# A change to a kernel

A Trainium2 kernel in Tile. Each change is traced through the code before it is run; then its result is given, and at the end why.

## The inputs

From the reference program:

~~~python
kernel_name = 'mk_pixart_seq_d2_seqx_r4_3214d6'
~~~

The reference program's inputs, by name, type and shape:

~~~text
x: float32 [32, 128, 256]
cond_1024: float32 [32, 256]
ctx_1024: float32 [32, 128, 256]
mask_BxS2_bf0: bool [32, 128]
L0_xcond_ada_w: float32 [256, 1536]
L0_xcond_ada_b: float32 [1536]
L0_xcond_qkv_w: float32 [256, 768]
L0_xcond_qkv_b: float32 [768]
L0_xcond_sa_proj_w: float32 [256, 256]
L0_xcond_sa_proj_b: float32 [256]
L0_xcond_q_w: float32 [256, 256]
L0_xcond_q_b: float32 [256]
L0_xcond_kv_w: float32 [256, 512]
L0_xcond_kv_b: float32 [512]
L0_xcond_ca_proj_w: float32 [256, 256]
L0_xcond_ca_proj_b: float32 [256]
L0_xcond_fc1_w: float32 [256, 1024]
L0_xcond_fc1_b: float32 [1024]
L0_xcond_fc2_w: float32 [1024, 256]
L0_xcond_fc2_b: float32 [256]
L1_xcond_ln1_w: float32 [512, 256]
L1_xcond_ln1_b: float32 [512]
L1_xcond_ln2_w: float32 [512, 256]
L1_xcond_ln2_b: float32 [512]
L1_xcond_ln3_w: float32 [512, 256]
L1_xcond_ln3_b: float32 [512]
L1_xcond_qkv_w: float32 [768, 256]
L1_xcond_sa_out_w: float32 [256, 256]
L1_xcond_q_w: float32 [256, 256]
L1_xcond_k_w: float32 [256, 256]
L1_xcond_v_w: float32 [256, 256]
L1_xcond_ca_out_w: float32 [256, 256]
L1_xcond_ffn_w1: float32 [1024, 256]
L1_xcond_ffn_b1: float32 [1024]
L1_xcond_ffn_w2: float32 [256, 1024]
L1_xcond_ffn_b2: float32 [256]
~~~

## The kernel

This version passes the check below. Lines that stand in the diff are not repeated here, as marked.

~~~python
from contextlib import ExitStack
import numpy as np
import concourse.bass as bass
import concourse.tile as tile
from concourse import mybir
from concourse._compat import with_exitstack
from concourse.masks import make_identity
F32 = mybir.dt.float32
U8 = mybir.dt.uint8
AF = mybir.ActivationFunctionType
ALU = mybir.AluOpType
AX = mybir.AxisListType
PSUM = bass.MemoryType.PSUM
P = 128
B, S, D, H, HD, DF = 32, 128, 256, 16, 16, 1024
KC = D // P
FC = DF // P
GB = 2
GT = GB * S
# ... lines 20 to 26 stand in the diff
class Clock:
# ... lines 28 to 34 stand in the diff
            took *= self.PACE
        end = max(ready + self.HOP, self.free[engine]) + took
        self.free[engine] = end
        return end + self.DRAIN if engine == "pe" else end
    def act(self, ready, took, table=None):
        if table and table != self.table:
            took += self.TABLE
            self.table = table
        return self.run("act", ready, took)
    def dma(self, ready, took=2.3):
        self.free["sp"] = max(ready + self.HOP, self.free["sp"]) + 0.06
# ... lines 46 to 54 stand in the diff
        self.waiting = []
    def spawn(self, gen, owner):
        self.step([gen, None, owner])
    def step(self, task):
        task[1] = next(task[0], None)
        if task[1] is not None:
            self.waiting.append(task)
    def order(self, task, start):
        rank = task[1][2]
        return (rank, task[2].group, start)
    def run(self):
        while self.waiting:
            def start(task):
                ready, kinds, _ = task[1]
                return max(ready() if callable(ready) else ready, self.clock.slot(kinds))
            now = self.clock.free["pe"] + 0.05
            task = min(self.waiting, key=lambda t: (0,) + self.order(t, start(t)) if start(t) <= now else (1, start(t)))
            assert start(task) < NEVER
            self.waiting.remove(task)
            self.step(task)
class Stream:
# ... lines 76 to 92 stand in the diff
        self.there = [0.0, NEVER]
    def used(self):
        self.left -= 1
        if self.left == 0:
            self.there[1] = self.load()
@with_exitstack
def two_blocks(ctx: ExitStack, tc: tile.TileContext, a: dict, out: bass.AP):
    nc = tc.nc
    def pool(name, bufs, **kw):
        return ctx.enter_context(tc.tile_pool(name=name, bufs=bufs, **kw))
    const = pool("const", 1)
    dram = pool("dram", 1, space=bass.MemoryType.DRAM)
    dram2 = pool("dram2", 2 * NS, space=bass.MemoryType.DRAM)
    ps_sc = pool("ps_sc", 1, space=PSUM)
# ... lines 107 to 116 stand in the diff
        return ps_mm.tile(shape, F32, tag="mm", name=name)
    def load(t, name, eng=None):
        (eng or nc.sync).dma_start(out=t, in_=a[name].rearrange("(c p) n -> p c n", p=P))
        return clock.dma(clock.free["pe"], 6.0)
    def weight(rows, cols, uses, *names):
        t = const.tile([P, rows // P, cols], F32, name=f"w_{names[0]}")
        def second():
            n = cols // len(names)
            for i, name in enumerate(names):
                end = load(t[:, :, i * n:(i + 1) * n], f"L1_xcond_{name}")
            return end
        return Weight(t, uses, second)
    w_qkv = weight(D, 3 * D, 3, "qkv_w")
    w_sa = weight(D, D, 1, "sa_out_w")
    w_q = weight(D, D, 1, "q_w")
    w_kv = weight(D, 2 * D, 2, "k_w", "v_w")
    w_ca = weight(D, D, 1, "ca_out_w")
    w_fc1 = weight(D, DF, FC, "ffn_w1")
    w_fc2 = weight(DF, D, 1, "ffn_w2")
    ident = const.tile([P, P], F32, name="ident")
    make_identity(nc, ident)
    neg_half = const.tile([P, GB], F32, name="neg_half")
    nc.gpsimd.memset(neg_half, -0.5)
    rows = const.tile([P, C + 1], F32, name="rows")
    nc.sync.dma_start(out=rows, in_=a["rows"])
# ... lines 142 to 154 stand in the diff
        n = a[name].shape[0] // P
        nc.scalar.dma_start(out=flat[at:at + n, :], in_=a[name].rearrange("(c p) -> c p", p=P))
        vectors[name] = (at, at + n)
        at += n
    n_vectors = at
    cols = const.tile([P, n_vectors], F32, name="cols")
    vectors = {name: cols[:, lo:hi] for name, (lo, hi) in vectors.items()}
    c_ada = vectors["L0_xcond_ada_b"]
    c_ln = [vectors[f"L1_xcond_ln{i}_b"] for i in (1, 2, 3)]
    c_qkv = vectors["L0_xcond_qkv_b"]
    c_q = vectors["L0_xcond_q_b"]
# ... lines 166 to 177 stand in the diff
    nc.scalar.dma_start(out=ada_hi, in_=src[:, :, 4 * D:])
# ... lines 179 to 185 stand in the diff
    load(w_q.t, "L0_xcond_q_w")
    load(w_ca.t, "L0_xcond_ca_proj_w")
    def load_rows(name, src, n=P):
        t = const.tile([n, D], F32, name=f"r_{name}")
        nc.sync.dma_start(out=t, in_=src.partition_broadcast(n))
        return t
    gbias = {name: load_rows(f"gate_{name}", a["L0_xcond_ada_b"][at:at + D], B)
             for name, at in (("sa", 2 * D), ("ff", 5 * D))}
    r_sa = load_rows("sa", a["L0_xcond_sa_proj_b"])
    r_ca = load_rows("ca", a["L0_xcond_ca_proj_b"])
    r_fc2 = load_rows("fc2", a["L0_xcond_fc2_b"])
    r_f2 = load_rows("f2", a["L1_xcond_ffn_b2"])
    masks = dram.tile([B, S], F32, name="mask_dram")
    zeros = dram.tile([B, S], F32, name="zero_dram")
# ... lines 200 to 213 stand in the diff
        ps = mm([P, KC, B], f"ps_emb_{name}")
        for c in range(KC):
            nc.tensor.transpose(ps[:, c, :], src[:, c * P:(c + 1) * P], ident[:B, :B])
        embT[name] = const.tile([P, KC, B], F32, name=f"embT_{name}")
        nc.vector.tensor_copy(embT[name], ps)
    ps = mm([P, n_vectors], "ps_cols")
    nc.tensor.transpose(ps, flat[:n_vectors, :], ident[:n_vectors, :n_vectors])
    nc.vector.tensor_copy(cols, ps)
    mf = p_s.tile([B, S], F32, tag="mask", name="mf", bufs=2)
    nc.vector.tensor_scalar(mf, m8, -BIG, None, ALU.mult)
    nc.sync.dma_start(out=masks, in_=mf)
    def modulation(name, w, emb, bias, wcol, bcol, one):
        ps = mm([P, KC, B], f"ps_mod_{name}")
        t = const.tile([P, KC, B], F32, name=f"mod_{name}")
        for c in range(KC):
            at = wcol + c * P
            for k in range(KC):
                nc.tensor.matmul(
                    ps[:, c, :], lhsT=w[:, k, at:at + P], rhs=embT[emb][:, k, :],
                    start=(k == 0), stop=(k == KC - 1),
                )
        for c in range(KC):
            b = bias[:, bcol // P + c:bcol // P + c + 1]
            nc.vector.tensor_scalar(t[:, c, :], ps[:, c, :], b, 1.0 if one else 0.0, ALU.add, ALU.add)
        end = clock.run("dve", clock.run("pe", 0.0, 1.0), 0.4)
        clock.hold("mm", end)
        return t
    mods, gates = {}, {}
    mods["L0", "sa"] = (modulation("sa_scale", ada_lo, "silu", c_ada, D, D, True),
                        modulation("sa_shift", ada_lo, "silu", c_ada, 0, 0, False))
    def gated(name, w, wcol):
        ps = mm([B, D], f"ps_gate_{name}")
        for k in range(KC):
            nc.tensor.matmul(ps, lhsT=embT["silu"][:, k, :], rhs=w[:, k, wcol:wcol + D],
                             start=(k == 0), stop=(k == KC - 1))
        t = gbias[name]
        nc.vector.tensor_tensor(t, ps, t, ALU.add)
        end = clock.run("dve", clock.run("pe", 0.0, 0.9), 0.4)
        clock.hold("mm", end)
        gates[name] = dram.tile([B, D], F32, name=f"gate_dram_{name}")
# ... lines 254 to 260 stand in the diff
            nc.tensor.matmul(ps, lhsT=wide[:, k, :], rhs=w[:, k, :], start=(k == 0), stop=(k == KC - 1))
        nc.vector.tensor_tensor(row, row, ps, ALU.add)
        end = clock.run("dve", clock.run("pe", 0.0, 0.9), 0.8)
        clock.hold("mm", end)
    def the_rest():
        yield 12.0, "mm", 2
        gated("sa", ada_lo, 2 * D)
        yield 12.0, "mm", 2
        with_values("sa", r_sa, c_qkv[:, 2 * KC:3 * KC], w_sa.t)
        yield 12.0, "mm", 2
        with_values("ca", r_ca, c_kv[:, KC:2 * KC], w_ca.t)
        yield 12.0, "mm", 2
        shift = modulation("ff_shift", ada_lo, "silu", c_ada, 3 * D, 3 * D, False)
        load(w_fc1.t, "L0_xcond_fc1_w")
        yield 12.0, "mm", 2
        mods["L0", "ff"] = (modulation("ff_scale", ada_hi, "silu", c_ada, 0, 4 * D, True), shift)
        yield 12.0, "mm", 2
        gated("ff", ada_hi, D)
        for i in (1, 2, 3):
            yield 12.0, "mm", 2
            gamma = modulation(f"ln{i}_gamma", lnw[i - 1], "raw", c_ln[i - 1], 0, 0, True)
            yield 12.0, "mm", 2
            mods["L1", i] = gamma, modulation(f"ln{i}_beta", lnw[i - 1], "raw", c_ln[i - 1], D, D, False)
# ... lines 284 to 289 stand in the diff
        for b in range(GB):
            st = p_s.tile([P, 6], F32, tag="st", name=f"st_{name}_{b}")
            nc.vector.bn_stats(st, x[:, b, :])
            nc.vector.bn_aggr(mv[:, b, :], st)
        t = clock.run("dve", ready, 1.2)
        ve = p_s.tile([P, GB], F32, tag="ve", name=f"ve_{name}")
        nc.gpsimd.tensor_scalar(ve, mv[:, :, 1], eps, None, ALU.add)
        rstd = p_s.tile([P, GB], F32, tag="rstd", name=f"rstd_{name}")
        nc.gpsimd.tensor_tensor(rstd, ve, neg_half, ALU.pow)
        t = clock.run("pool", t, 1.3)
        yield t, "", 0
        xn = wm.tokens(f"xn_{name}")
        for b in range(GB):
            nc.vector.tensor_scalar(xn[:, b, :], x[:, b, :], mv[:, b, 0:1], rstd[:, b:b + 1],
                                    ALU.subtract, ALU.mult)
        t = clock.run("dve", t, 1.0)
        return (yield from transposed(wm.xt, xn, t, mod, g, name))
    def transposed(to, xn, t, mod, g, name):
        yield (lambda: t if mod is None or mod in mods else NEVER), "mm", 1
        ps = mm([P, KC, GB, S], f"ps_xt_{name}")
        for c in range(KC):
            for b in range(GB):
                nc.tensor.transpose(ps[:, c, b, :], xn[:, b, c * P:(c + 1) * P], ident)
        t = clock.run("pe", t, 0.44)
        if mod is None:
            nc.scalar.copy(to.rearrange("p c (b s) -> p c b s", s=S), ps)
            t = clock.act(t, 0.6)
        else:
            scale, shift = mods[mod]
            ends = []
            for b in range(GB):
                for c in range(KC):
                    at = g * GB + b
                    one = to[:, c, b * S:(b + 1) * S]
                    if c:
                        nc.scalar.activation(one, ps[:, c, b, :], AF.Identity,
                                             bias=shift[:, c, at:at + 1], scale=scale[:, c, at:at + 1])
                        ends.append(clock.act(t, 0.45))
                    else:
                        nc.vector.tensor_scalar(one, ps[:, c, b, :], scale[:, c, at:at + 1],
                                                shift[:, c, at:at + 1], ALU.mult, ALU.add)
                        ends.append(clock.run("dve", t, 0.41))
            t = max(ends)
        clock.hold("mm", t)
        return t
    def after(wm, w, ready):
        at = int(wm.group >= NG)
        return lambda: max(ready() if callable(ready) else ready, w.there[at])
    def rows_T(w, col, src, n, name):
        ps = mm([P, n, GT], f"ps_{name}")
        for c in range(n):
            for k in range(KC):
                at = col + c * P
                nc.tensor.matmul(ps[:, c, :], lhsT=w.t[:, k, at:at + P], rhs=src[:, k, :],
# ... lines 344 to 350 stand in the diff
            for k in range(KC):
                nc.tensor.matmul(ps[:, b, :], lhsT=src[:, k, b * S:(b + 1) * S],
# ... lines 353 to 367 stand in the diff
            t = clock.act(t, 0.47)
            for e in range(2):
# ... lines 370 to 381 stand in the diff
        nc.gpsimd.tensor_tensor(st[:, 0], st[:, 0], st[:, 1], ALU.add)
        t = clock.run("pool", t, 1.27)
        yield t, "", 0
        for e in range(2):
# ... lines 386 to 395 stand in the diff
            for c in range(C):
                for r in range(R):
                    nc.tensor.matmul(sc[:, r, c * S:(c + 1) * S], lhsT=lhs(slice(32 * r, 32 * r + 32), c),
                                     rhs=rhs(slice(32 * r, 32 * r + 32), c), start=True, stop=True)
            return sc
        def maxima(b):
            cut = slice(b * S, (b + 1) * S)
            sc = group_rows(b, lambda p, c: q[p, c, cut], lambda p, c: k[p, c, cut], "s")
            end = clock.run("pe", t, 0.9)
            for r in range(0, R, 2):
                nc.vector.tensor_reduce(top[:, r:r + 2, TOP:TOP + 2 * C:2],
                                        sc[:, r:r + 2, :].rearrange("p r (c s) -> p r c s", s=S), AX.X, ALU.max)
            if masked:
                at = top[:, :, TOP:TOP + 2 * C:2]
                nc.vector.tensor_scalar(at, at, 2.0, 0.5, ALU.mult, ALU.mult)
            t_top[b] = clock.run("dve", end, 2.4)
            clock.hold("sc", t_top[b])
        def queries(b):
            cut = slice(b * S, (b + 1) * S)
# ... lines 415 to 436 stand in the diff
            for c in range(C):
                for r in range(R):
# ... lines 439 to 453 stand in the diff
            at = clock.dma(end)
            for c in range(C):
                nc.sync.dma_start(out=wm.xt[64 * (c % 2):64 * (c % 2) + 64, c // 2, :], in_=ou[0:P:2, c, :])
                clock.dma(end)
            yield at - 0.3, "", 0
            few = p_s.tile([P, w], F32, tag="few", name=f"few_{name}")
            nc.sync.dma_start(out=few, in_=sums.rearrange("c r (t w) -> (c r t) w", w=w))
            at = clock.dma(at)
            yield at, "", 0
            nc.vector.reciprocal(few, few)
            at = clock.run("dve", at, 0.4)
            inv = dram2.tile([H, GT], F32, tag="inv", name=f"inv_{name}")
# ... lines 466 to 472 stand in the diff
                last = clock.dma(at, 2.8)
# ... lines 474 to 496 stand in the diff
                if gate is None:
                    nc.gpsimd.tensor_tensor(x[:, b, :], x[:, b, :], bias, ALU.add)
                else:
                    gb = p_s.tile([P, D], F32, tag="gb", name=f"gb_{name}_{b}", bufs=2)
                    nc.gpsimd.tensor_tensor(gb, gate[:, b, :], bias, ALU.mult)
                    nc.gpsimd.tensor_tensor(x[:, b, :], x[:, b, :], gb, ALU.add)
                    clock.run("pool", 0.0, 0.8)
                clock.run("pool", 0.0, 0.8)
        yield after(wm, w, ready), "mm", 1
        t = ready() if callable(ready) else ready
        ps = mm([P, GB, D], f"ps_{name}")
        for b in range(GB):
            for k in range(n):
                nc.tensor.matmul(ps[:, b, :], lhsT=lhs(k, b), rhs=w.t[:, k, :], start=(k == 0), stop=(k == n - 1))
        w.used()
        t = clock.run("pe", t, 0.86 * n)
        if gate is None:
            nc.vector.tensor_tensor(x, ps, x, ALU.add)
            t = clock.run("dve", t, 0.69)
            clock.hold("mm", t)
        else:
            nc.vector.tensor_tensor(gate, ps, gate, ALU.mult)
            t = clock.run("dve", t, 0.69)
            clock.hold("mm", t)
            nc.gpsimd.tensor_tensor(x, gate, x, ALU.add)
# ... lines 522 to 586 stand in the diff
            t_cxt = yield from transposed(wm.cxt, cx, t, None, g, f"cx{wm.group}")
            t = yield from normed_T(wm, x, tx, 1e-6 if first else 1e-5, ("L0", "sa") if first else ("L1", 1), g,
                                    f"{'a' if first else 'd'}{g}")
            t = yield from (first_block if first else second_block)(wm, x, t, t_cxt, g)
            if first:
                gate = yield from load_gate(wm, "ff", g)
                to, args = middle, (w_fc1, c_fc1, w_fc2, r_fc2, gate, f"c{g}")
# ... lines 594 to 620 stand in the diff
_TURNED = {"L1_xcond_qkv_w": 2, "L1_xcond_q_w": 1, "L1_xcond_k_w": 1}
def _constants():
    half = HD // 2
    row = np.arange(P)
    inv = 1.0 / np.float32(10000.0) ** (np.arange(half, dtype=np.float32) / np.float32(half))
    ang = np.arange(S, dtype=np.float32)[None, :] * inv[row % half][:, None].astype(np.float32)
    cos, sin = np.tile(np.cos(ang), GB), np.tile(np.sin(ang), GB)
    rope = np.stack([np.stack([cos, sin], 1), np.stack([-sin, cos], 1)], 1)
    at = row % (P // R)
    rows = np.stack([at == TOP + 2 * c for c in range(C)] + [at == MASK], 1)
    return {k: np.ascontiguousarray(v, np.float32) for k, v in (("rope", rope), ("rows", rows))}
def _halves_first(w):
    return w.reshape(D, H, 2, HD // 2).transpose(0, 2, 1, 3).reshape(D, D)
def kernel(**inputs):
    import concourse.bacc as bacc
    from concourse.bass_utils import run_bass_kernel_spmd
    nc = bacc.Bacc("TRN2", target_bir_lowering=False, num_devices=1)
    arrays, args = {}, {}
    for name, v in {**inputs, **_constants()}.items():
        v = np.asarray(v)
        if name in _TRANSPOSED:
            v = v.T
        if name in _TURNED:
            n = _TURNED[name]
            v = np.concatenate([_halves_first(v[:, i * D:(i + 1) * D]) for i in range(n)] + [v[:, n * D:]], 1)
        v = np.ascontiguousarray(v)
        arrays[f"in_{name}"] = v
        args[name] = nc.dram_tensor(f"in_{name}", v.shape, mybir.dt.from_np(v.dtype), kind="ExternalInput").ap()
    out = nc.dram_tensor("out", (B, S, D), F32, kind="ExternalOutput").ap()
    with tile.TileContext(nc) as tc, tc.manual_schedule():
        two_blocks(tc, args, out)
    r = run_bass_kernel_spmd(nc, [arrays], core_ids=[0])
    return r.results[0]["out"]
~~~

## The check

Each version is built for the chip and then run in the instruction-level simulator with its race detector on. The run must end, and the outputs must be finite and agree with the reference within bounds. A version can fail by a data race, a semaphore race, a deadlock, NaN or inf, wrong values, a read of memory that it has not written, or a refusal by the build. The simulator fills memory that was never written with NaN and refuses most reads of bytes that still belong to an earlier tile. Tile gives a tile its slot at its first write; tiles of one tag take their slots in the order in which the code first writes them, while other ready work may be reordered; a deadlock over slots is found when the kernel is built.

## Change 1, to the kernel above

~~~diff
--- before.py
+++ after.py
@@ -20,7 +20,8 @@
 NG = B // GB
 SCALE = HD ** -0.5
 BIG = 3.0e38
-NS = 4
+NS = 6
+NA = 3
 R, C = 4, 4
 TOP, MASK = 1, 9
 NEVER = 1e9
@@ -28,7 +29,8 @@
     HOP, TABLE, PACE, DRAIN = 0.12, 1.3, 1.1, 0.35
     def __init__(self):
         self.free = dict.fromkeys(("pe", "dve", "act", "pool", "sp"), 0.0)
-        self.slots = {"sc": [0.0], "at": [0.0, 0.0], "mm": [0.0, 0.0], "pt": [0.0, 0.0]}
+        many = {"sc": 1, "at": 2, "mm": 2, "pt": 2, "set": NA, "ou": NA, "st": 2, "ht": 2, "x": NS + 1}
+        self.slots = {kind: [0.0] * n for kind, n in many.items()}
         self.table = None
     def run(self, engine, ready, took):
         if engine == "pe":
@@ -46,9 +48,15 @@
         return self.free["sp"] + took
     def slot(self, kinds):
         return max([min(self.slots[k]) for k in kinds.split()], default=0.0)
-    def hold(self, kind, until, since=None):
+    def take(self, kind):
         at = self.slots[kind]
-        at[at.index(min(at) if since is None else since)] = until
+        i = at.index(min(at))
+        at[i] = NEVER
+        return i
+    def give(self, kind, i, at):
+        self.slots[kind][i] = at
+    def hold(self, kind, until):
+        self.give(kind, self.take(kind), until)
 class Tasks:
     def __init__(self, clock):
         self.clock = clock
@@ -76,17 +84,17 @@
     def __init__(self, pool, const, i):
         self.group = i
         self.y = pool(f"y{i}", 1)
-        self.h = pool(f"h{i}", 3)
+        self.xt = const.tile([P, KC, GT], F32, name=f"xt{i}")
+        self.cxt = const.tile([P, KC, GT], F32, name=f"cxt{i}")
+    def tokens(self, name):
+        return self.y.tile([P, GB, D], F32, tag="y", name=name)
+class Heads:
+    def __init__(self, const, i):
         self.q = const.tile([P, C, GT], F32, name=f"queries{i}")
         self.k = const.tile([P, C, GT], F32, name=f"keys{i}")
         self.v = const.tile([P, GB, D, 2], F32, name=f"values{i}")
-        self.xt = const.tile([P, KC, GT], F32, name=f"xt{i}")
-        self.cxt = const.tile([P, KC, GT], F32, name=f"cxt{i}")
         self.top = const.tile([P, R, P // R], F32, name=f"top{i}")
-    def tokens(self, name):
-        return self.y.tile([P, GB, D], F32, tag="y", name=name)
-    def part(self, shape, name):
-        return self.h.tile(shape, F32, tag="h", name=name)
+        self.qa = const.tile([P, C, S], F32, name=f"qa{i}")
 class Weight:
     def __init__(self, t, uses, load):
         self.t, self.left, self.load = t, uses * NG, load
@@ -107,10 +115,14 @@
     ps_at = pool("ps_at", 2, space=PSUM)
     ps_mm = pool("ps_mm", 2, space=PSUM)
     streams = [Stream(pool, const, i) for i in range(NS)]
-    xs = pool("xs", NS + 1)
-    p_p = pool("p_p", 4)
-    p_a = pool("p_a", NS)
-    p_s = pool("p_s", 4)
+    heads = [Heads(const, i) for i in range(NA)]
+    xs = [const.tile([P, GB, D], F32, name=f"x{i}") for i in range(NS + 1)]
+    exps = [[const.tile([P, 2, C * S], F32, name=f"exp{i}_{r}") for r in range(0, R, 2)] for i in range(2)]
+    ous = [const.tile([P, C, GT], F32, name=f"ou{i}") for i in range(NA)]
+    sts = [const.tile([P, 4, GT], F32, name=f"st{i}") for i in range(2)]
+    hts = [[const.tile([P, FC // 2, GT], F32, name=f"ht{i}_{f}") for f in range(2)] for i in range(2)]
+    p_a = pool("p_a", 1)
+    p_s = pool("p_s", NS + 2)
     clock = Clock()
     tasks = Tasks(clock)
     def mm(shape, name):
@@ -142,13 +154,14 @@
     rope = const.tile([P, 2, 2, GT], F32, name="rope")
     ada_lo, late = w_fc1.t, w_fc2.t.rearrange("p (k n) d -> p k (n d)", k=KC)
     ada_hi, lnw = late[:, :, 0:2 * D], [late[:, :, 2 * D:]]
-    lnw += [streams[NS - 1].part([P, KC, 2 * D], f"lnw{i}") for i in (2, 3)]
-    cond = p_a.tile([B, D], F32, tag="qa", name="cond")
+    lnw += [t.rearrange("p (k f) n -> p k (f n)", k=KC) for t in hts[1]]
+    clock.slots["ht"][1] = NEVER
+    cond = p_a.tile([B, D], F32, name="cond")
     nc.sync.dma_start(out=cond, in_=a["cond_1024"])
     src = a["L0_xcond_ada_w"].rearrange("(c p) n -> p c n", p=P)
     nc.scalar.dma_start(out=ada_lo[:, :, 0:2 * D], in_=src[:, :, 0:2 * D])
     vectors = {}
-    flat = p_a.tile([64, P], F32, tag="qa", name="flat")
+    flat = p_a.tile([64, P], F32, name="flat")
     at = 0
     for name in ("L0_xcond_ada_b", "L1_xcond_ln1_b", "L1_xcond_ln2_b", "L1_xcond_ln3_b", "L0_xcond_qkv_b",
                  "L0_xcond_q_b", "L0_xcond_kv_b", "L0_xcond_fc1_b", "L1_xcond_ffn_b1"):
@@ -166,12 +179,11 @@
     c_kv = vectors["L0_xcond_kv_b"]
     c_fc1 = vectors["L0_xcond_fc1_b"]
     c_f1 = vectors["L1_xcond_ffn_b1"]
-    def load_pair(pool, tag, src, g):
-        t = pool.tile([P, GB, D], F32, tag=tag, name=f"{tag}_in_{g}")
+    def load_pair(t, src, g):
         nc.sync.dma_start(out=t, in_=src[g * GB:(g + 1) * GB].rearrange("b s d -> s b d"))
         return t, clock.dma(clock.free["pe"], 4.0)
     def load_group(wm, g):
-        return load_pair(xs, "x", a["x"], g), load_pair(wm.y, "y", a["ctx_1024"], g)
+        return load_pair(xs[g], a["x"], g), load_pair(wm.tokens(f"y_in_{g}"), a["ctx_1024"], g)
     loads = [load_group(streams[0], 0)]
     load(w_qkv.t, "L0_xcond_qkv_w")
     nc.scalar.dma_start(out=ada_lo[:, :, 2 * D:], in_=src[:, :, 2 * D:4 * D])
@@ -179,7 +191,7 @@
     for i in (1, 2, 3):
         load(lnw[i - 1], f"L1_xcond_ln{i}_w", nc.scalar)
     loads += [load_group(streams[i], i) for i in range(1, NS)]
-    m8 = p_a.tile([B, S], U8, tag="qa", name="m8")
+    m8 = p_a.tile([B, S], U8, name="m8")
     nc.sync.dma_start(out=m8, in_=a["mask_BxS2_bf0"])
     load(w_kv.t, "L0_xcond_kv_w")
     load(w_sa.t, "L0_xcond_sa_proj_w")
@@ -200,14 +212,14 @@
     zf = p_s.tile([B, S], F32, tag="mask", name="zf", bufs=2)
     nc.gpsimd.memset(zf, 0.0)
     nc.sync.dma_start(out=zeros, in_=zf)
-    for i, wm in enumerate(streams):
+    for i, hd in enumerate(heads):
         eng = nc.vector if i == 0 else nc.gpsimd
-        eng.memset(wm.top, 0.0)
+        eng.memset(hd.top, 0.0)
         for c in range(C):
-            eng.tensor_copy(wm.q[:, c, :], rows[:, C:C + 1].to_broadcast([P, GT]))
-            eng.tensor_copy(wm.k[:, c, :], rows[:, c:c + 1].to_broadcast([P, GT]))
-        eng.memset(wm.v, 1.0)
-    silu = p_a.tile([B, D], F32, tag="qa", name="silu")
+            eng.tensor_copy(hd.q[:, c, :], rows[:, C:C + 1].to_broadcast([P, GT]))
+            eng.tensor_copy(hd.k[:, c, :], rows[:, c:c + 1].to_broadcast([P, GT]))
+        eng.memset(hd.v, 1.0)
+    silu = p_a.tile([B, D], F32, name="silu")
     nc.scalar.activation(silu, cond, AF.Silu)
     embT = {}
     for name, src in (("silu", silu), ("raw", cond)):
@@ -254,7 +266,7 @@
         nc.sync.dma_start(out=gates[name], in_=t)
         clock.dma(end)
     def with_values(name, row, bias, w):
-        wide = p_a.tile([P, KC, P], F32, tag="qa", name=f"wide_{name}")
+        wide = p_a.tile([P, KC, P], F32, tag="wide", name=f"wide_{name}")
         ps = mm([P, D], f"ps_bias_{name}")
         for k in range(KC):
             nc.vector.tensor_copy(wide[:, k, :], bias[:, k:k + 1].to_broadcast([P, P]))
@@ -284,6 +296,7 @@
             if i == 1:
                 load(w_fc2.t, "L0_xcond_fc2_w")
         nc.sync.dma_start(out=rope, in_=a["rope"])
+        clock.give("ht", 1, clock.free["pe"])
     def normed_T(wm, x, ready, eps, mod, g, name):
         mv = p_s.tile([P, GB, 2], F32, tag="mv", name=f"mv_{name}")
         yield ready, "", 0
@@ -344,7 +357,7 @@
                                  start=(k == 0), stop=(k == KC - 1))
         w.used()
         return ps
-    def values(wm, w, col, src, t, name):
+    def values(wm, hd, w, col, src, t, name):
         yield after(wm, w, t), "mm", 3
         ps = mm([P, GB, D], f"ps_v_{name}")
         for b in range(GB):
@@ -353,15 +366,16 @@
                                  rhs=w.t[:, k, col:col + D], start=(k == 0), stop=(k == KC - 1))
         w.used()
         end = clock.run("pe", t, 1.72)
-        nc.scalar.copy(wm.v[:, :, :, 0], ps)
+        nc.scalar.copy(hd.v[:, :, :, 0], ps)
         end = clock.act(end, 0.6)
         clock.hold("mm", end)
         return end
     def plain(to, wm, w, col, src, t, bias, name):
-        yield after(wm, w, t), "mm", 3
+        yield after(wm, w, t), "mm st", 3
         ps = rows_T(w, col, src, KC, name)
         t = clock.run("pe", t, 1.72)
-        st = wm.part([P, KC, GT], f"st_{name}")
+        slot = clock.take("st")
+        st = sts[slot]
         for c in range(KC):
             at = col // P + c
             nc.scalar.activation(st[:, c, :], ps[:, c, :], AF.Identity, bias=bias[:, at:at + 1])
@@ -370,12 +384,14 @@
                 nc.sync.dma_start(out=to[0:P:2, 2 * c + e, :], in_=st[64 * e:64 * e + 64, c, :])
                 there = clock.dma(t)
         clock.hold("mm", t)
+        clock.give("st", slot, there)
         return there
     def turned(to, wm, w, col, src, t, name):
-        yield after(wm, w, t), "mm", 3
+        yield after(wm, w, t), "mm st", 3
         ps = rows_T(w, col, src, KC, name)
         t = clock.run("pe", t, 1.72)
-        st = wm.part([P, 2, 2, GT], f"st_{name}")
+        slot = clock.take("st")
+        st = sts[slot].rearrange("p (a e) s -> p a e s", a=2)
         nc.vector.tensor_tensor(st, ps.unsqueeze(2).to_broadcast([P, 2, 2, GT]), rope, ALU.mult)
         t = clock.run("dve", t, 1.25)
         clock.hold("mm", t)
@@ -386,10 +402,11 @@
             for c in range(C):
                 nc.sync.dma_start(out=to[2 * e:P:4, c, :], in_=st[32 * c:32 * c + 32, 0, e, :])
                 there = clock.dma(t)
+        clock.give("st", slot, there)
         return there
-    def attention(wm, masked, t, name, done):
-        q, k, v, top = wm.q, wm.k, wm.v, wm.top
-        qa, pt = {}, {}
+    def attention(wm, hd, masked, t, name, done):
+        q, k, v, top, qa = hd.q, hd.k, hd.v, hd.top, hd.qa
+        pt = {}
         t_top, t_qa, t_pt = {}, {}, {}
         def group_rows(b, lhs, rhs, what):
             sc = ps_sc.tile([P, R, C * S], F32, tag="sc", name=f"{what}_{name}_{b}")
@@ -415,22 +432,18 @@
             ps = ps_at.tile([P, S], F32, tag="at", name=f"topT_{name}_{b}")
             nc.tensor.transpose(ps, top.rearrange("p r i -> p (r i)"), ident)
             end = clock.run("pe", t_top[b], 0.11)
-            qa[b] = p_a.tile([P, C, S], F32, tag="qa", name=f"qa_{name}_{b}")
-            nc.vector.tensor_tensor(qa[b], q[:, :, cut], ps.unsqueeze(1).to_broadcast([P, C, S]), ALU.subtract)
+            nc.vector.tensor_tensor(qa, q[:, :, cut], ps.unsqueeze(1).to_broadcast([P, C, S]), ALU.subtract)
             t_qa[b] = clock.run("dve", end, 0.69)
             clock.hold("at", t_qa[b])
         def exponentials(b):
             cut = slice(b * S, (b + 1) * S)
-            sc = group_rows(b, lambda p, c: k[p, c, cut], lambda p, c: qa[b][p, c, :], "t")
+            sc = group_rows(b, lambda p, c: k[p, c, cut], lambda p, c: qa[p, c, :], "t")
             end = clock.run("pe", t_qa[b], 0.9)
-            pt[b] = []
+            pt[b] = clock.take("pt")
             for r in range(0, R, 2):
-                e = p_p.tile([P, 2, C * S], F32, tag="pt", name=f"pt_{name}_{b}_{r}")
-                nc.scalar.activation(e, sc[:, r:r + 2, :], AF.Exp, scale=SCALE)
-                pt[b].append(e)
+                nc.scalar.activation(exps[pt[b]][r // 2], sc[:, r:r + 2, :], AF.Exp, scale=SCALE)
             t_pt[b] = clock.act(end, 1.98, "exp")
             clock.hold("sc", t_pt[b])
-            clock.hold("pt", NEVER + t_pt[b])
         def products(b, ou):
             cut = slice(b * S, (b + 1) * S)
             av = ps_at.tile([P, C * S], F32, tag="at", name=f"av_{name}_{b}")
@@ -439,15 +452,16 @@
                     at = (R * c + r) * HD
                     lhs = v[:, b, at:at + HD, :].rearrange("p d t -> p (d t)")
                     nc.tensor.matmul(av[32 * r:32 * r + 32, c * S:(c + 1) * S], lhsT=lhs,
-                                     rhs=pt[b][r // 2][:, r % 2, c * S:(c + 1) * S], start=True, stop=True)
+                                     rhs=exps[pt[b]][r // 2][:, r % 2, c * S:(c + 1) * S], start=True, stop=True)
             end = clock.run("pe", t_pt[b], 0.9)
-            clock.hold("pt", end, NEVER + t_pt[b])
+            clock.give("pt", pt[b], end)
             nc.scalar.copy(ou[:, :, cut], av.rearrange("p (c s) -> p c s", s=S))
             end = clock.act(end, 0.6)
             clock.hold("at", end)
             return end
-        def over_sums(ou, end):
+        def over_sums(slot, end):
             w = H * GT // P
+            ou = ous[slot]
             yield end, "", 0
             sums = dram2.tile([C, R, GT], F32, tag="sums", name=f"sums_{name}")
             nc.sync.dma_start(out=sums.rearrange("c r s -> r c s"), in_=ou[1:P:32, :, :])
@@ -466,7 +480,7 @@
             nc.sync.dma_start(out=inv.rearrange("h (t w) -> (h t) w", w=w), in_=few)
             at = clock.dma(at)
             yield at - 0.3, "", 0
-            by = wm.part([P, KC, GT], f"by_{name}")
+            by = ou[:, 0:KC, :]
             for c in range(KC):
                 nc.sync.dma_start(out=by[:, c, :],
                                   in_=inv[8 * c:8 * c + 8, :].unsqueeze(1).to_broadcast([8, HD, GT]))
@@ -474,23 +488,25 @@
             yield last, "", 0
             nc.vector.tensor_tensor(wm.xt, wm.xt, by, ALU.mult)
             done.append(clock.run("dve", last, 0.65))
-        ou = None
+            clock.give("ou", slot, done[0])
+        slot = None
         for b in range(GB + 2):
             if b < GB:
                 yield t, "sc", 0
                 maxima(b)
             if b >= 2:
-                yield t_pt[b - 2], "at", 1
-                if ou is None:
-                    ou = wm.part([P, C, GT], f"ou_{name}")
-                end = products(b - 2, ou)
+                yield t_pt[b - 2], "at" if slot is not None else "at ou", 1
+                if slot is None:
+                    slot = clock.take("ou")
+                end = products(b - 2, ous[slot])
             if 1 <= b <= GB:
                 yield t_qa[b - 1], "sc pt", 0
                 exponentials(b - 1)
             if b < GB:
                 yield t_top[b], "at", 0
                 queries(b)
-        tasks.spawn(over_sums(ou, end), wm)
+        tasks.spawn(over_sums(slot, end), wm)
+        return end
     def project(wm, x, lhs, n, w, ready, bias, gate, name):
         if bias is not None:
             for b in range(GB):
@@ -522,65 +538,79 @@
             t = clock.run("pool", t, 1.27)
         return t
     def fed_forward(wm, x, t, w1, b1, w2, b2, gate, name):
-        ht = []
+        slot = None
         for f in range(FC):
-            yield after(wm, w1, t), "mm", 3
-            if f % (FC // 2) == 0:
-                ht.append(wm.part([P, FC // 2, GT], f"ht_{name}_{f}"))
+            yield after(wm, w1, t), "mm ht" if slot is None else "mm", 3
+            if slot is None:
+                slot = clock.take("ht")
+                ht = hts[slot]
             ps = rows_T(w1, f * P, wm.xt, 1, f"h_{name}_{f}")
             end = clock.run("pe", t, 0.86)
-            nc.scalar.activation(ht[-1][:, f % (FC // 2), :], ps[:, 0, :], AF.Gelu, bias=b1[:, f:f + 1])
+            nc.scalar.activation(ht[f // (FC // 2)][:, f % (FC // 2), :], ps[:, 0, :], AF.Gelu, bias=b1[:, f:f + 1])
             end = clock.act(end, 0.42, "gelu")
             clock.hold("mm", end)
         def lhs(k, b):
             return ht[k // (FC // 2)][:, k % (FC // 2), b * S:(b + 1) * S]
-        return (yield from project(wm, x, lhs, FC, w2, end, b2, gate, name))
+        t = yield from project(wm, x, lhs, FC, w2, end, b2, gate, name)
+        clock.give("ht", slot, clock.free["pe"])
+        return t
     def load_gate(wm, which, g):
         yield lambda: 0.0 if which in gates else NEVER, "", 0
         t = wm.tokens(f"gate_{which}_{g}")
         nc.sync.dma_start(out=t, in_=gates[which][g * GB:(g + 1) * GB, :].partition_broadcast(P))
         clock.dma(0.0)
         return t
-    def mask_row(wm, src, g):
+    def mask_row(hd, src, g):
         row = src.rearrange("b s -> (b s)")[g * GT:(g + 1) * GT].unsqueeze(0).unsqueeze(0)
-        nc.sync.dma_start(out=wm.k[MASK:P:32, :, :], in_=row.to_broadcast([R, C, GT]))
-        clock.dma(0.0)
-    def attended(wm, x, masked, ts, w, bias, gate, eps, mod, g, name, then):
+        nc.sync.dma_start(out=hd.k[MASK:P:32, :, :], in_=row.to_broadcast([R, C, GT]))
+        return clock.dma(0.0)
+    def attended(wm, at, x, masked, ts, w, bias, gate, eps, mod, g, name, then):
         done = []
-        yield from attention(wm, masked, ts, name, done)
+        end = yield from attention(wm, heads[at], masked, ts, name, done)
         if masked:
-            mask_row(wm, zeros, 0)
+            end = mask_row(heads[at], zeros, 0)
+        clock.give("set", at, end)
         t = yield from project(wm, x, lambda k, b: wm.xt[:, k, b * S:(b + 1) * S], KC, w,
                                lambda: done[0] if done else NEVER, bias, gate, name)
         return (yield from normed_T(wm, x, t, eps, mod, g, then))
     middle = dram.tile([B, S, D], F32, name="middle")
     todo = list(range(NS, 2 * NG))
-    spare = [1]
+    def take_heads():
+        yield 0.0, "set", 0
+        return clock.take("set")
     def first_block(wm, x, t, t_cxt, g):
         n = f"a{g}"
-        yield from plain(wm.q, wm, w_qkv, 0, wm.xt, t, c_qkv, f"q_{n}")
+        at = yield from take_heads()
+        hd = heads[at]
+        yield from plain(hd.q, wm, w_qkv, 0, wm.xt, t, c_qkv, f"q_{n}")
         gate = yield from load_gate(wm, "sa", g)
-        tk = yield from plain(wm.k, wm, w_qkv, D, wm.xt, t, c_qkv, f"k_{n}")
-        yield from values(wm, w_qkv, 2 * D, wm.xt, t, n)
-        t = yield from attended(wm, x, False, tk, w_sa, r_sa, gate, 1e-6, None, g, n, f"b{g}")
+        tk = yield from plain(hd.k, wm, w_qkv, D, wm.xt, t, c_qkv, f"k_{n}")
+        yield from values(wm, hd, w_qkv, 2 * D, wm.xt, t, n)
+        t = yield from attended(wm, at, x, False, tk, w_sa, r_sa, gate, 1e-6, None, g, n, f"b{g}")
         n = f"b{g}"
-        yield from plain(wm.k, wm, w_kv, 0, wm.cxt, t_cxt, c_kv, f"k_{n}")
-        mask_row(wm, masks, g)
-        tq = yield from plain(wm.q, wm, w_q, 0, wm.xt, t, c_q, f"q_{n}")
-        yield from values(wm, w_kv, D, wm.cxt, t_cxt, n)
-        return (yield from attended(wm, x, True, tq, w_ca, r_ca, None, 1e-6, ("L0", "ff"), g, n, f"c{g}"))
+        at = yield from take_heads()
+        hd = heads[at]
+        yield from plain(hd.k, wm, w_kv, 0, wm.cxt, t_cxt, c_kv, f"k_{n}")
+        mask_row(hd, masks, g)
+        tq = yield from plain(hd.q, wm, w_q, 0, wm.xt, t, c_q, f"q_{n}")
+        yield from values(wm, hd, w_kv, D, wm.cxt, t_cxt, n)
+        return (yield from attended(wm, at, x, True, tq, w_ca, r_ca, None, 1e-6, ("L0", "ff"), g, n, f"c{g}"))
     def second_block(wm, x, t, t_cxt, g):
         n = f"d{g}"
-        yield from turned(wm.q, wm, w_qkv, 0, wm.xt, t, f"q_{n}")
-        tk = yield from turned(wm.k, wm, w_qkv, D, wm.xt, t, f"k_{n}")
-        yield from values(wm, w_qkv, 2 * D, wm.xt, t, n)
-        t = yield from attended(wm, x, False, tk, w_sa, None, None, 1e-5, ("L1", 2), g, n, f"e{g}")
+        at = yield from take_heads()
+        hd = heads[at]
+        yield from turned(hd.q, wm, w_qkv, 0, wm.xt, t, f"q_{n}")
+        tk = yield from turned(hd.k, wm, w_qkv, D, wm.xt, t, f"k_{n}")
+        yield from values(wm, hd, w_qkv, 2 * D, wm.xt, t, n)
+        t = yield from attended(wm, at, x, False, tk, w_sa, None, None, 1e-5, ("L1", 2), g, n, f"e{g}")
         n = f"e{g}"
-        yield from turned(wm.k, wm, w_kv, 0, wm.cxt, t_cxt, f"k_{n}")
-        tq = yield from turned(wm.q, wm, w_q, 0, wm.xt, t, f"q_{n}")
-        yield from values(wm, w_kv, D, wm.cxt, t_cxt, n)
-        return (yield from attended(wm, x, False, tq, w_ca, None, None, 1e-5, ("L1", 3), g, n, f"f{g}"))
-    def stream(wm, loaded):
+        at = yield from take_heads()
+        hd = heads[at]
+        yield from turned(hd.k, wm, w_kv, 0, wm.cxt, t_cxt, f"k_{n}")
+        tq = yield from turned(hd.q, wm, w_q, 0, wm.xt, t, f"q_{n}")
+        yield from values(wm, hd, w_kv, D, wm.cxt, t_cxt, n)
+        return (yield from attended(wm, at, x, False, tq, w_ca, None, None, 1e-5, ("L1", 3), g, n, f"f{g}"))
+    def stream(wm, mine, loaded):
         while loaded:
             first, g = wm.group < NG, wm.group % NG
             (x, tx), (cx, t) = loaded
@@ -594,27 +624,27 @@
             else:
                 to, args = out, (w_fc1, c_f1, w_fc2, r_f2, None, f"f{g}")
             then = todo.pop(0) if todo else None
-            loaded = []
-            def load_x():
-                loaded.append(load_pair(xs, "x", a["x"] if then < NG else middle, then % NG))
-            early = then is not None and spare[0] > 0
-            if early:
-                spare[0] -= 1
-                load_x()
+            loaded, other = [], None
+            def load_x(i):
+                loaded.append(load_pair(xs[i], a["x"] if then < NG else middle, then % NG))
+            if then is not None and clock.slot("x") < NEVER:
+                other = clock.take("x")
+                load_x(other)
             t = yield from fed_forward(wm, x, t, *args)
             yield t, "", 0
             nc.sync.dma_start(out=to[g * GB:(g + 1) * GB].rearrange("b s d -> s b d"), in_=x)
-            clock.dma(t)
+            end = clock.dma(t)
             if then is not None:
-                if early:
-                    spare[0] += 1
+                if other is None:
+                    load_x(mine)
                 else:
-                    load_x()
-                loaded.append(load_pair(wm.y, "y", a["ctx_1024"], then % NG))
+                    clock.give("x", mine, end)
+                    mine = other
+                loaded.append(load_pair(wm.tokens(f"y_in_{then}"), a["ctx_1024"], then % NG))
                 wm.group = then
     tasks.spawn(the_rest(), streams[0])
     for i in range(NS):
-        tasks.spawn(stream(streams[i], loads[i]), streams[i])
+        tasks.spawn(stream(streams[i], clock.take("x"), loads[i]), streams[i])
     tasks.run()
 _TRANSPOSED = [f"L1_xcond_{n}" for n in (
     "ln1_w", "ln2_w", "ln3_w", "qkv_w", "sa_out_w", "q_w", "k_w", "v_w", "ca_out_w", "ffn_w1", "ffn_w2")]
~~~

### Trace

1. The diff, in order.
 - Constants: NS 4→6, NA=3.
 - Clock: slot kinds set, ou, st, ht and x are added; `hold` becomes `give(take)`.
 - Stream loses q, k, v, top and the `h` pool. Heads (three) holds q, k, v, top and one `qa` of [P,4,128].
 - xs, exps, ous, sts and hts become const tiles picked by index. p_a has 1 buffer and p_s has NS+2.
 - lnw 2 and 3 move into `hts[1]`, with that slot set to NEVER until `the_rest` ends.
 - cond, flat, m8, silu and wide get their own tags.
 - plain, turned, attention, over_sums and fed_forward take and give indices. `by` becomes `ou[:, 0:KC, :]`.
 - A stream swaps x buffers through `mine` and `other`.

2. Space, in bytes per partition.
 - Weights 32768. Other const (ident, rope 4096, six row tiles 6144, mods 2560, embT 512, cols and small) about 14100. Sum about 46900.
 - Streams 6×(2048+2048+2048)=36864. Heads 3×(3×4096+512+2048)=44544. xs 7×2048=14336.
 - exps 16384, ous 12288, sts 8192, hts 16384, p_a 3712, p_s about 5100.
 - Total about 204700. The Trainium skill's SBUF page gives about 208 KiB usable, 212992, so about 8 KiB is spare. The same sum for the old version is about 210700, so the need falls. PSUM stays 4+2+2 banks.

3. Const tiles have no slot release, so an overwrite emitted too early would give wrong data. Is `qa` overwritten before `exponentials` reads it? b=0: maxima(0), queries(0) writes qa. b=1: maxima(1), exponentials(0) reads qa, then queries(1) writes it. b=2: products(0), exponentials(1). b=3: products(1). Each write is consumed before the next. `top` follows the same order: queries(0) reads it before maxima(1).

4. exps: `pt[b] = clock.take("pt")` marks the slot NEVER, and `clock.give("pt", pt[b], end)` follows the matmuls in products. products(0) is emitted before exponentials(1), so one attention holds one slot at a time. Both halves, `exps[pt[b]][r // 2]`, are written for r=0 and 2, and products reads those two.

5. ou: taken before products(0), with "at ou" in that yield. The conditional expression binds inside the tuple, so three elements remain. `ous[slot]` is filled for both b on all 128 partitions. over_sums emits the DMAs `in_=ou[0:P:2, c, :]` and the sums read, and only later writes `by[:, c, :]` into ou columns 0 and 1. The DMA page says a shared queue gives no order, but Tile tracks this write after read on the tile and supplies a semaphore. The multiply is emitted before `clock.give("ou", slot, done[0])`. `by` is [P,2,256], matching xt.

6. sts: plain has the give after its DMAs. turned keeps the slot over `yield t, "", 0`, and a second stream sees NEVER or takes the other buffer. The rearrange of [P,4,256] to [P,2,2,256] equals the old shape. plain uses only c=0 and 1, which it writes.

7. hts and lnw: "p (k f) n -> p k (f n)" with k=2 gives [P,2,512], the shape that ln2_w and ln3_w load. Could feed-forward overwrite them early? Slot 1 is NEVER until `clock.give("ht", 1, clock.free["pe"])`, after the last modulation is emitted. Slot 0 serves one stream meanwhile. w_fc2's first load sits after the ln1 modulations; `the_rest` has rank 2 against rank 3 for the eight FF chunks and is ready at 12.0, so it is emitted before the first fc2 project.

8. Head sets: constant rows 1,3,5,7,9 of each 32 and the ones in v are prepared for all three. Projections write even rows only (`0:P:2`, `2*e:P:4`). MASK row 9 is written by `mask_row(hd, masks, g)` and restored by `mask_row(heads[at], zeros, 0)` before the set is given, so an unmasked user finds zero. The set is given after the last products is emitted; over_sums reads nothing of the head set.

9. Can the planner deadlock and trip `assert start(task) < NEVER`?
 - ou against pt: two attentions may hold pt and wait for ou, and a third holds ou and waits for pt. At most three attentions exist, with three ou slots; any other ou belongs to over_sums, which needs no slot, so it finishes and frees one.
 - Sets against weight reload: group 16 takes a set, then waits on `w_qkv.there[1]`, which needs all 16 first-block groups. Three second-block holders while group 15 lacks a set would stop everything. Group 15 starts before 16, asks earlier at rank 0, and wins by lower group or by list place. It then holds its set through its qkv uses.
 - Stage e: any second-block group first passes project with `w_sa.there[1]`, so all first-block groups have left project a. Group 15 asks for its stage b set then, while group 16 still awaits the reload, its project and a norm. Stage d holders end their attention and give their sets back without needing anyone.
 - ht: w_fc1 reload implies that every first-block group already holds or has finished with ht, so `w_fc2.there[1]` comes.

10. x buffers: `clock.take("x")` yields 0..5 in order, matching `xs[g]`. Index 6 is spare. With `other` taken, its load is emitted during FF; mine is given only after the store from x is emitted. Without it, `load_x(mine)` follows the store. `loaded` stays x first, y second. The early load of group 16 reads middle group 0, stored long before.

11. Small pools: mv, ve, rstd, st and few have 8 buffers for six streams, one live set each. gb is allocated and used between yields. wide_ca reuses wide_sa's single slot after its matmuls are emitted. y keeps its old sequence xn, gate, xn, y_in. Sums and inv are DRAM tiles of `dram2`, opened with `2 * NS`.

12. Leftover names: every printed use of `wm.part`, `p_p`, `wm.q` and `load_pair` is replaced, and both arguments of `hold` remain valid. The unprinted lines carry no change.

13. Weighing: the riskiest new access is three shared head sets taken before the weight wait. Rank and group order, with the w_sa gate, close it. The other one, `by` inside ou, is closed by Tile's dependency and the late give. No fault was found, so the forecast is a pass, with the leftover risk in the planner's slot order.

Verdict before the run: it passes the check (chance of passing: 86 in 100).

### Result

The version passed the check. It also gave the right result on a Trainium2 chip.

## Why change 1 passed

A near version deadlocked:

~~~text
DeadlockException: Deadlock detected!
Tile mv_a5_381 (needed by I-384, InstBNStatsAggregate from kernel.py::306) is waiting for a slot of tag 'mv' of pool 'p_s' (bufs=4); all of that tag's slots are held by mv_a1_310, mv_a2_327, mv_a3_344, mv_a4_364.
If the tiles on a line above must be live at the same time, raise bufs= for their tag or give some of them another tag.
  line 680, in kernel: with tile.TileContext(nc) as tc, tc.manual_schedule():
~~~

From that version to this one:

~~~diff
--- before.py
+++ after.py
@@ -123,5 +123,5 @@
     hts = [[const.tile([P, FC // 2, GT], F32, name=f"ht{i}_{f}") for f in range(2)] for i in range(2)]
     p_a = pool("p_a", 1)
-    p_s = pool("p_s", 4)
+    p_s = pool("p_s", NS + 2)
     clock = Clock()
     tasks = Tasks(clock)
~~~

The place where six streams could most easily have broken the kernel is the tile `mv` in `normed_T`. `bn_aggr` writes it, then `yield t, "", 0` lets the planner step other streams, and only afterwards does the `tensor_scalar` that forms `xn` read it. A stream runs one norm at a time, so it holds at most one `mv`, and six streams hold at most six. `p_s = pool("p_s", NS + 2)` gives eight buffers to each tag that sets no `bufs` of its own. `few` also lives across a yield, but each stream holds at most one, because `project` waits for `done` and a stream has one `over_sums` at a time.

The near version differs only in `pool("p_s", 4)`. Its message shows `mv_a1_310`, `mv_a2_327`, `mv_a3_344` and `mv_a4_364` holding all four slots while `mv_a5_381` waits at I-384. The releasing reads of the four holders likely come later in the code, on the same Vector queue as the waiting `bn_aggr`, so none can free a slot. The planner's clock has no kind for `p_s` and cannot prevent this; here the buffer count does. The old depth of 4 sufficed for the old `NS = 4`. The rule comes from the code and the message.

The trace in hindsight. The forecast was right. Step 11 decided it: "8 buffers for six streams, one live set each". One phrase there is false: "y keeps its old sequence xn, gate, xn, y_in". In a first-block group the tiles are xn, gate, xn, xn, gate, then y_in. This does not harm the conclusion. Step 10 says that the load into `other` is emitted during the feed-forward; the code calls `load_x(other)` before `fed_forward` starts, which is equally safe because that buffer is free. Step 13 ranked the head sets as riskiest and left out `p_s`, where the near version broke. The byte totals of step 2 recount correctly, about 204700 new and about 210700 old. Steps 7 and 9 rest partly on estimated planner order; the pass settles those slot doubts for this build, and the chip run gave the right result.

To carry over. When the number of interleaved streams rises, count for each pool tag the tiles that stay live across a yield, and compare that with its buffers, especially for small tiles that the kernel's own slot planner does not track.
